# Vector-engine arithmetic and its semaphore waits in the second recurrent layer's step

A Trainium2 kernel in raw Bass, reviewed for correctness before it was run.

## The reference

~~~python
import numpy as np
import jax
import jax.numpy as jnp
def _softmax(x, axis=-1):
    return jax.nn.softmax(x, axis=axis)
def _gelu(x):
    return jax.nn.gelu(x, approximate=True)
def _silu(x):
    return jax.nn.silu(x)
def _sigmoid(x):
    return jax.nn.sigmoid(x)
def _layernorm(x, axis=-1, eps=1e-05):
    m = jnp.mean(x, axis=axis, keepdims=True)
    v = jnp.var(x, axis=axis, keepdims=True)
    return (x - m) / jnp.sqrt(v + eps)
def _scatter_add(tgt, idx, src, axis=0):
    return tgt.at[idx].add(src)
def _segment_sum(src, seg, n):
    return jax.ops.segment_sum(src, seg, n)
kernel_name = 'mk_cond_resid_d2_seqx_r2_667f55'
def setup_inputs(seed: int=0):
    np.random.seed(seed)
    _w = jnp.asarray
    def _rec_inputs():
        import jax
        import jax.numpy as jnp
        _rk = jax.random.key(seed)
        x = 0.0001044 + 1 * jax.random.normal(jax.random.fold_in(_rk, 1), (2, 2048, 512), jnp.float32)
        _lenS = 2048 - jax.random.randint(jax.random.fold_in(_rk, 7), (2,), 0, max(1, 2048 // 4) + 1, jnp.int32)
        _lenS2 = 2048 - jax.random.randint(jax.random.fold_in(_rk, 8), (2,), 0, max(1, 2048 // 4) + 1, jnp.int32)
        cond_1024 = 0.00141218 + 0.997886 * jax.random.normal(jax.random.fold_in(_rk, 11), (2, 512), jnp.float32)
        return (x, cond_1024)
    x, cond_1024 = _rec_inputs()
    def _L0_cond_setup():
        import jax, jax.numpy as jnp
        import numpy as np
        B, T, C = (64, 256, 512)
        key = jax.random.key(seed)
        ks = jax.random.split(key, 17)
        s_in = 1.0 / np.sqrt(C)
        def lin(kw, kb, fan_in):
            s = 1.0 / np.sqrt(fan_in)
            W = jax.random.uniform(kw, (C, fan_in), jnp.float32, -s, s)
            b = jax.random.uniform(kb, (C,), jnp.float32, -s, s)
            return (W, b)
        Wxz, bxz = lin(ks[0], ks[1], C)
        Whz, bhz = lin(ks[2], ks[3], C)
        Wxr, bxr = lin(ks[4], ks[5], C)
        Whr, bhr = lin(ks[6], ks[7], C)
        Wxh, bxh = lin(ks[8], ks[9], C)
        Whh, bhh = lin(ks[10], ks[11], C)
        Whq, bhq = lin(ks[12], ks[13], C)
        X = jax.random.normal(ks[14], (B, T, C), jnp.float32)
        h0 = jax.random.normal(ks[15], (B, C), jnp.float32)
        return {'X': X, 'h0': h0, 'Wxz': Wxz, 'bxz': bxz, 'Whz': Whz, 'bhz': bhz, 'Wxr': Wxr, 'bxr': bxr, 'Whr': Whr, 'bhr': bhr, 'Wxh': Wxh, 'bxh': bxh, 'Whh': Whh, 'bhh': bhh, 'Whq': Whq, 'bhq': bhq}
    _L0_cond_all = _L0_cond_setup()
    _L0_cond_in = {k: v for k, v in _L0_cond_all.items() if k in ('Wxz', 'bxz', 'Whz', 'bhz', 'Wxr', 'bxr', 'Whr', 'bhr', 'Wxh', 'bxh', 'Whh', 'bhh', 'Whq', 'bhq')}
    del _L0_cond_all
    def _L1_cond_setup():
        import jax, jax.numpy as jnp
        import numpy as np
        INPUT_DIM = 512
        LATENT_DIM = 512
        key = jax.random.key(seed)
        ks = jax.random.split(key, 8)
        B, T = (64, 256)
        concat_dim = INPUT_DIM + LATENT_DIM
        s = lambda fan_in: 1.0 / np.sqrt(fan_in)
        return {'x': jax.random.normal(ks[0], (B, T, INPUT_DIM), dtype=jnp.float32), 'h0': jax.random.normal(ks[1], (B, LATENT_DIM), dtype=jnp.float32), 'w_W': jax.random.uniform(ks[2], (concat_dim, 2 * LATENT_DIM), jnp.float32, -s(concat_dim), s(concat_dim)), 'w_b': jax.random.uniform(ks[3], (2 * LATENT_DIM,), jnp.float32, -s(concat_dim), s(concat_dim)), 'wx_W': jax.random.uniform(ks[4], (INPUT_DIM, LATENT_DIM), jnp.float32, -s(INPUT_DIM), s(INPUT_DIM)), 'wx_b': jax.random.uniform(ks[5], (LATENT_DIM,), jnp.float32, -s(INPUT_DIM), s(INPUT_DIM)), 'wh_W': jax.random.uniform(ks[6], (LATENT_DIM, LATENT_DIM), jnp.float32, -s(LATENT_DIM), s(LATENT_DIM)), 'wh_b': jax.random.uniform(ks[7], (LATENT_DIM,), jnp.float32, -s(LATENT_DIM), s(LATENT_DIM))}
    _L1_cond_all = _L1_cond_setup()
    _L1_cond_in = {k: v for k, v in _L1_cond_all.items() if k in ('w_W', 'w_b', 'wx_W', 'wx_b', 'wh_W', 'wh_b')}
    del _L1_cond_all
    return {'x': x, 'cond_1024': cond_1024, 'L0_cond_Wxz': _L0_cond_in['Wxz'], 'L0_cond_bxz': _L0_cond_in['bxz'], 'L0_cond_Whz': _L0_cond_in['Whz'], 'L0_cond_bhz': _L0_cond_in['bhz'], 'L0_cond_Wxr': _L0_cond_in['Wxr'], 'L0_cond_bxr': _L0_cond_in['bxr'], 'L0_cond_Whr': _L0_cond_in['Whr'], 'L0_cond_bhr': _L0_cond_in['bhr'], 'L0_cond_Wxh': _L0_cond_in['Wxh'], 'L0_cond_bxh': _L0_cond_in['bxh'], 'L0_cond_Whh': _L0_cond_in['Whh'], 'L0_cond_bhh': _L0_cond_in['bhh'], 'L0_cond_Whq': _L0_cond_in['Whq'], 'L0_cond_bhq': _L0_cond_in['bhq'], 'L1_cond_w_W': _L1_cond_in['w_W'], 'L1_cond_w_b': _L1_cond_in['w_b'], 'L1_cond_wx_W': _L1_cond_in['wx_W'], 'L1_cond_wx_b': _L1_cond_in['wx_b'], 'L1_cond_wh_W': _L1_cond_in['wh_W'], 'L1_cond_wh_b': _L1_cond_in['wh_b']}
def reference(x, cond_1024, L0_cond_Wxz, L0_cond_bxz, L0_cond_Whz, L0_cond_bhz, L0_cond_Wxr, L0_cond_bxr, L0_cond_Whr, L0_cond_bhr, L0_cond_Wxh, L0_cond_bxh, L0_cond_Whh, L0_cond_bhh, L0_cond_Whq, L0_cond_bhq, L1_cond_w_W, L1_cond_w_b, L1_cond_wx_W, L1_cond_wx_b, L1_cond_wh_W, L1_cond_wh_b):
    import jax
    import jax.numpy as jnp
    def _L0_cond_ref(X, h0, Wxz, bxz, Whz, bhz, Wxr, bxr, Whr, bhr, Wxh, bxh, Whh, bhh, Whq, bhq):
        import jax, jax.numpy as jnp
        import numpy as np
        B, T, C = (64, 256, 512)
        Xz = jnp.einsum('btc,hc->tbh', X, Wxz) + bxz
        Xr = jnp.einsum('btc,hc->tbh', X, Wxr) + bxr
        Xh = jnp.einsum('btc,hc->tbh', X, Wxh) + bxh
        def step(H, xs):
            xz, xr, xh = xs
            Z = jax.nn.sigmoid(xz + H @ Whz.T + bhz)
            R = jax.nn.sigmoid(xr + H @ Whr.T + bhr)
            H_tilda = jnp.tanh(xh + R * H @ Whh.T + bhh)
            H_new = Z * H + (1.0 - Z) * H_tilda
            Y = H_new @ Whq.T + bhq
            return (H_new, Y)
        _, Ys = jax.lax.scan(step, h0, (Xz, Xr, Xh))
        return jnp.transpose(Ys, (1, 0, 2))
    def _L1_cond_ref(x, h0, w_W, w_b, wx_W, wx_b, wh_W, wh_b):
        import jax, jax.numpy as jnp
        import numpy as np
        INPUT_DIM = 512
        LATENT_DIM = 512
        xT = jnp.swapaxes(x, 0, 1)
        def step(h, x_t):
            fused = jax.nn.sigmoid(jnp.concatenate([x_t, h], axis=-1) @ w_W + w_b)
            hidden_state, output_state = jnp.split(fused, 2, axis=-1)
            memory_state = x_t @ wx_W + wx_b + hidden_state * (h @ wh_W + wh_b)
            h_new = output_state * h + (1.0 - output_state) * jnp.tanh(memory_state)
            return (h_new, h_new)
        _, hs = jax.lax.scan(step, h0, xT)
        return jnp.swapaxes(hs, 0, 1)
    x = x + _L0_cond_ref(x, cond_1024, L0_cond_Wxz, L0_cond_bxz, L0_cond_Whz, L0_cond_bhz, L0_cond_Wxr, L0_cond_bxr, L0_cond_Whr, L0_cond_bhr, L0_cond_Wxh, L0_cond_bxh, L0_cond_Whh, L0_cond_bhh, L0_cond_Whq, L0_cond_bhq)
    x = x + _L1_cond_ref(x, cond_1024, L1_cond_w_W, L1_cond_w_b, L1_cond_wx_W, L1_cond_wx_b, L1_cond_wh_W, L1_cond_wh_b)
    return x
_drawn_inputs = setup_inputs
def setup_inputs(seed=0):
    import zlib
    import numpy as np
    out = dict(_drawn_inputs(seed))
    spreads = {}
    factors = {'cond_1024': 3.557,
     'L0_cond_bxz': 24.041,
     'L0_cond_Whz': 4.227,
     'L0_cond_bhz': 26.163,
     'L0_cond_Wxr': 8.0,
     'L0_cond_bxr': 200.0,
     'L0_cond_Whr': 8.0,
     'L0_cond_bhr': 200.0,
     'L0_cond_bxh': 4.403,
     'L0_cond_bhh': 4.351,
     'L1_cond_w_b': 25.599,
     'L1_cond_wx_b': 2.814,
     'L1_cond_wh_b': 5.718}
    for name, (base, spread) in spreads.items():
        noise = np.random.default_rng([zlib.crc32(name.encode()), seed]).standard_normal(out[name].shape)
        drawn = base * np.exp(spread * noise) if base else spread * noise
        out[name] = jnp.asarray(drawn.astype(out[name].dtype))
    for name, factor in factors.items():
        out[name] = (out[name] * factor).astype(out[name].dtype)
    return out
~~~

## The kernel before

This version passed the check below.

~~~python
import numpy as np
from contextlib import ExitStack
import concourse.bass as bass
from concourse import mybir
P = 128
Q = 32
G = P // Q
def gated_recurrences(nc: bass.Bass, x_t, h_init, w_x0, w_rz, w_h, w_y, w_x1, w_fow, bias, out_t):
    fp32 = mybir.dt.float32
    ALU = mybir.AluOpType
    ACT = mybir.ActivationFunctionType
    CHUNKS, _, J, TS, B = x_t.shape
    JB = J * B
    assert TS * B == Q and J * Q == P and CHUNKS >= 5
    Y_PRODUCTS = {0: 6, 1: 6, 2: 4}
    P0_PRODUCTS = {2: 1, 3: 3, 4: 2, 5: 3, 6: 2, 7: 3, 8: 2}
    P1_PRODUCTS = {9: 3, 10: 2, 11: 2, 12: 3, 13: 2, 14: 2, 15: 2}
    FOW_FIRST = 6
    assert all(sum(n.values()) == J * G for n in (Y_PRODUCTS, P0_PRODUCTS, P1_PRODUCTS))
    Y_TURN, P0_TURN, P1_TURN = 3, 9, 15
    X1_STEP = 4
    ctx = ExitStack()
    with ctx:
        def sb(name, shape):
            return ctx.enter_context(nc.sbuf_tensor(name, shape, fp32))
        def ps(name):
            return ctx.enter_context(nc.psum_tensor(name, [P, 512], fp32))
        def sem(name):
            return ctx.enter_context(nc.semaphore(name))
        wx0 = sb("wx0", [P, J, G, 3 * P])
        wrz = sb("wrz", [P, J, G, 2 * P])
        wh = sb("wh", [P, J, G, P])
        wy = sb("wy", [P, J, G, P])
        wx1 = sb("wx1", [P, J, G, 3 * P])
        wfow = sb("wfow", [P, J, G, 3 * P])
        biases = sb("biases", [P, 11, J])
        gate_bias0 = sb("gate_bias0", [P, 3, J])
        chunk_bias0 = sb("chunk_bias0", [P, 3 * J, Q])
        chunk_bias1 = sb("chunk_bias1", [P, 3 * J, Q])
        chunk_bias_y = sb("chunk_bias_y", [P, J, Q])
        hidden_bias = sb("hidden_bias", [P, J, B])
        h_first = sb("h_first", [P, J, B])
        x_in = sb("x_in", [P, J, Q])
        x_res = sb("x_res", [P, J, Q])
        h0_seq = sb("h0_seq", [P, J, Q])
        h0_last = sb("h0_last", [P, J, Q])
        y_t = sb("y_t", [P, J, Q])
        y_res = sb("y_res", [P, J, Q])
        x1 = sb("x1", [P, J, Q])
        x1_here = sb("x1_here", [P, J, Q])
        result = sb("result", [P, J, Q])
        next0 = sb("next0", [P, 3 * J, Q])
        next1 = sb("next1", [P, 3 * J, Q])
        proj0 = sb("proj0", [P, 3 * J, Q])
        proj1 = sb("proj1", [P, 3 * J, Q])
        h0 = sb("h0", [P, J, B])
        rz_t = sb("rz_t", [P, 2 * J, Q])
        h_t = sb("h_t", [P, J, Q])
        r_pre = sb("r_pre", [P, J, B])
        z_pre = sb("z_pre", [P, J, B])
        h_pre = sb("h_pre", [P, J, B])
        r = sb("r", [P, J, B])
        z = sb("z", [P, J, B])
        rh = sb("rh", [P, J, B])
        cand0 = sb("cand0", [P, J, B])
        kept0 = sb("kept0", [P, J, B])
        new0 = sb("new0", [P, J, B])
        h1 = sb("h1", [P, J, B])
        fow_t = sb("fow_t", [P, 3 * J, Q])
        f_pre = sb("f_pre", [P, J, B])
        o_pre = sb("o_pre", [P, J, B])
        f = sb("f", [P, J, B])
        o = sb("o", [P, J, B])
        hid = sb("hid", [P, J, B])
        gated = sb("gated", [P, J, B])
        mem = sb("mem", [P, J, B])
        cand1 = sb("cand1", [P, J, B])
        kept1 = sb("kept1", [P, J, B])
        new1 = sb("new1", [P, J, B])
        bank_rz, bank_h, bank_fow = ps("bank_rz"), ps("bank_h"), ps("bank_fow")
        bank_y, bank_p0, bank_p1 = ps("bank_y"), ps("bank_p0"), ps("bank_p1")
        consts_in = sem("consts_in")
        banks_cleared, biases_made = sem("banks_cleared"), sem("biases_made")
        x_in_loaded, x_res_loaded = sem("x_in_loaded"), sem("x_res_loaded")
        result_free = sem("result_free")
        y_mm, y_turned, y_res_done, x1_ready = sem("y_mm"), sem("y_turned"), sem("y_res_done"), sem("x1_ready")
        p0_mm, p0_turned, proj0_ready = sem("p0_mm"), sem("p0_turned"), sem("proj0_ready")
        p1_mm, p1_turned, proj1_ready = sem("p1_mm"), sem("p1_turned"), sem("proj1_ready")
        h0_last_ready, x1_here_ready = sem("h0_last_ready"), sem("x1_here_ready")
        rz_mm, h_mm = sem("rz_mm"), sem("h_mm")
        r_turned, r_summed, r_done = sem("r_turned"), sem("r_summed"), sem("r_done")
        z_turned, z_summed, z_done = sem("z_turned"), sem("z_summed"), sem("z_done")
        rh_done = sem("rh_done")
        h_turned, h_summed, cand0_done = sem("h_turned"), sem("h_summed"), sem("cand0_done")
        new0_done, h0_done, h0_kept = sem("new0_done"), sem("h0_done"), sem("h0_kept")
        fow_mm = sem("fow_mm")
        f_turned, f_summed, f_done = sem("f_turned"), sem("f_summed"), sem("f_done")
        o_turned, o_summed, o_done = sem("o_turned"), sem("o_summed"), sem("o_done")
        w_turned = sem("w_turned")
        hid_done, gated_done, mem_done = sem("hid_done"), sem("gated_done"), sem("mem_done")
        cand1_done, kept1_done, new1_done = sem("cand1_done"), sem("kept1_done"), sem("new1_done")
        h1_done, result_done = sem("h1_done"), sem("result_done")
        WEIGHTS = [(wx0, w_x0), (wrz, w_rz), (wh, w_h), (wy, w_y), (wx1, w_x1), (wfow, w_fow)]
        weights_in = [sem(f"{n}_in") for n in ("wx0", "wrz", "wh", "wy", "wx1", "wfow")]
        block = ctx.enter_context(nc.Block())
        def iterations(eng, body):
            body(0, True, False, False, True)
            body(1, True, False, True, True)
            with eng.Fori(2, CHUNKS) as c:
                body(c, True, True, True, True)
            body(CHUNKS, False, True, True, False)
            body(CHUNKS + 1, False, True, False, False)
        def turned(t, first, count):
            return t[:, first:first + count, 0:B]
        def columns(t, u, first=0, count=J):
            return t[:, first:first + count, u * B:(u + 1) * B]
        @block.sync
        def _(eng):
            def chunk_of(t, c):
                return t[bass.ds(c, 1)].rearrange("a p j t b -> p (a j) (t b)")
            eng.dma_start(x_in[:], chunk_of(x_t, 0)).then_inc(x_in_loaded, 16)
            eng.dma_start(biases[:], bias).then_inc(consts_in, 16)
            eng.dma_start(h_first[:], h_init).then_inc(consts_in, 16)
            eng.sem_inc(result_free, 16)
            for (to, of), there in zip(WEIGHTS, weights_in):
                eng.dma_start(to[:], of).then_inc(there, 16)
            eng.dma_start(x_res[:], chunk_of(x_t, 0)).then_inc(x_res_loaded, 16)
            def load_in(c, of):
                eng.wait_ge(p0_mm, c)
                eng.dma_start(x_in[:], chunk_of(x_t, of)).then_inc(x_in_loaded, 16)
            def load_res(c):
                eng.wait_ge(x1_ready, c)
                eng.dma_start(x_res[:], chunk_of(x_t, c)).then_inc(x_res_loaded, 16)
            def store(c):
                eng.wait_ge(result_done, (c + 1) * TS + 1)
                eng.dma_start(chunk_of(out_t, c), result[:]).then_inc(result_free, 16)
            load_in(1, 1)
            load_in(2, 2)
            load_res(1)
            load_in(3, 3)
            with eng.Fori(2, CHUNKS - 2) as c:
                load_res(c)
                load_in(c + 2, c + 2)
                store(c - 2)
            load_res(CHUNKS - 2)
            load_in(CHUNKS, CHUNKS - 1)
            store(CHUNKS - 4)
            load_res(CHUNKS - 1)
            for c in range(CHUNKS - 3, CHUNKS):
                store(c)
            eng.wait_ge(result_free, 16 * CHUNKS + 16)
            eng.wait_ge(x_in_loaded, 16 * CHUNKS + 16)
        @block.tensor
        def _(eng):
            BLOCKS = [(k, g) for k in range(J) for g in range(G)]
            def product(w, state, bank, blocks):
                rows, n = state.shape[2], w.shape[3]
                for k, g in blocks:
                    last = nc.tensor.matmul(bank[Q * g:Q * g + rows, 0:n], state[:, k, :], w[:, k, g, :],
                                            start=(k == 0), stop=(k == J - 1), skip_group_check=True)
                return last
            def part(counts, u):
                first = sum(n for v, n in counts.items() if v < u)
                n = counts.get(u, 0)
                return BLOCKS[first:first + n], n and first == 0, n and first + n == len(BLOCKS)
            def chunk_products(c, u, behind, ahead):
                blocks, begins, ends = part(Y_PRODUCTS, u)
                if behind and blocks:
                    if begins:
                        eng.wait_ge(h0_last_ready, c)
                    last = product(wy, h0_last, bank_y, blocks)
                    if ends:
                        last.then_inc(y_mm, 1)
                blocks, begins, ends = part(P0_PRODUCTS, u)
                if ahead and blocks:
                    if begins:
                        eng.wait_ge(x_in_loaded, (c + 2) * 16)
                    last = product(wx0, x_in, bank_p0, blocks)
                    if ends:
                        last.then_inc(p0_mm, 1)
                blocks, begins, ends = part(P1_PRODUCTS, u)
                if behind and blocks:
                    if begins:
                        eng.wait_ge(x1_ready, c)
                    last = product(wx1, x1, bank_p1, blocks)
                    if ends:
                        last.then_inc(p1_mm, 1)
            def iteration(c, layer0, layer1, behind, ahead):
                for there in weights_in[1:3] if not behind else weights_in[3:] if not layer1 else ():
                    eng.wait_ge(there, 16)
                for u in range(TS):
                    if layer0:
                        eng.wait_ge(h0_done, c * TS + (u + 1))
                        product(wrz, h0, bank_rz, BLOCKS).then_inc(rz_mm, 1)
                    chunk_products(c, u, behind, ahead)
                    if layer1:
                        eng.wait_ge(h1_done, (c - 2) * TS + (u + 1))
                        product(wfow, h1, bank_fow, BLOCKS[:FOW_FIRST])
                    if layer0:
                        eng.wait_ge(rh_done, c * TS + (u + 1))
                        product(wh, rh, bank_h, BLOCKS).then_inc(h_mm, 1)
                    if layer1:
                        product(wfow, h1, bank_fow, BLOCKS[FOW_FIRST:]).then_inc(fow_mm, 1)
            eng.wait_ge(weights_in[0], 16)
            eng.wait_ge(x_in_loaded, 16)
            product(wx0, x_in, bank_p0, BLOCKS).then_inc(p0_mm, 1)
            eng.wait_ge(banks_cleared, 3)
            iterations(eng, iteration)
        @block.scalar
        def _(eng):
            def iteration(c, layer0, layer1, behind, ahead):
                for u in range(TS):
                    if layer0:
                        step = c * TS + (u + 1)
                        eng.wait_ge(r_summed, step)
                        nc.scalar.activation(r[:], r_pre[:], ACT.Sigmoid).then_inc(r_done, 1)
                        eng.wait_ge(z_summed, step)
                        nc.scalar.activation(z[:], z_pre[:], ACT.Sigmoid).then_inc(z_done, 1)
                        eng.wait_ge(h_summed, step)
                        nc.scalar.activation(cand0[:], h_pre[:], ACT.Tanh).then_inc(cand0_done, 1)
                        eng.wait_ge(h0_done, step + 1)
                        nc.scalar.activation(columns(h0_seq, u), h0[:], ACT.Copy).then_inc(h0_kept, 1)
                        if u == TS - 1:
                            eng.wait_ge(h0_kept, step + 1)
                            nc.scalar.activation(h0_last[:], h0_seq[:], ACT.Copy).then_inc(h0_last_ready, 1)
                    if layer1:
                        step = (c - 2) * TS + (u + 1)
                        eng.wait_ge(f_summed, step)
                        nc.scalar.activation(f[:], f_pre[:], ACT.Sigmoid).then_inc(f_done, 1)
                        eng.wait_ge(o_summed, step)
                        nc.scalar.activation(o[:], o_pre[:], ACT.Sigmoid).then_inc(o_done, 1)
                        eng.wait_ge(mem_done, step)
                        nc.scalar.activation(cand1[:], mem[:], ACT.Tanh).then_inc(cand1_done, 1)
            eng.sem_inc(h0_kept, 1)
            iterations(eng, iteration)
        @block.vector
        def _(eng):
            def flat(t):
                return t.rearrange("p j c -> p (j c)")
            def turn(to, bank, first, count):
                return nc.vector.transpose(flat(to[:, first:first + count, :]), bank[:, first * Q:(first + count) * Q])
            def new_share(to, gate, candidate):
                return nc.vector.scalar_tensor_tensor(out=to[:], in0=gate[:], scalar=1.0, in1=candidate[:],
                                                      op0=ALU.subtract, op1=ALU.mult)
            def set_up():
                for bank in (bank_rz, bank_h, bank_fow):
                    nc.vector.memset(bank[:], 0.0).then_inc(banks_cleared, 1)
                eng.wait_ge(consts_in, 32)
                nc.vector.tensor_copy(h0[:], h_first[:]).then_inc(h0_done, 1)
                nc.vector.tensor_copy(h1[:], h_first[:]).then_inc(h1_done, 1)
                nc.vector.tensor_tensor(gate_bias0[:], biases[:, 0:3, :], biases[:, 3:6, :], ALU.add).then_inc(biases_made, 1)
                for to, of in ((chunk_bias_y, biases[:, 6, :]), (hidden_bias, biases[:, 10, :]),
                               (chunk_bias1, biases[:, 7:10, :].rearrange("p m j -> p (m j)"))):
                    nc.vector.tensor_copy(to[:], of.unsqueeze(2).to_broadcast(list(to.shape))).then_inc(biases_made, 1)
                eng.wait_ge(biases_made, 4)
                of = gate_bias0[:].rearrange("p m j -> p (m j)")
                nc.vector.tensor_copy(chunk_bias0[:], of.unsqueeze(2).to_broadcast([P, 3 * J, Q])).then_inc(biases_made, 1)
            def chunk_turns(c, u, behind, ahead):
                if behind and u == Y_TURN:
                    eng.wait_ge(y_mm, c)
                    turn(y_t, bank_y, 0, J).then_inc(y_turned, 1)
                if ahead and u == P0_TURN:
                    eng.wait_ge(p0_mm, c + 2)
                    turn(next0, bank_p0, 0, 3 * J).then_inc(p0_turned, 1)
                if behind and u == P1_TURN:
                    eng.wait_ge(p1_mm, c)
                    turn(next1, bank_p1, 0, 3 * J).then_inc(p1_turned, 1)
            def iteration(c, layer0, layer1, behind, ahead):
                for u in range(TS):
                    if layer0:
                        step = c * TS + (u + 1)
                        eng.wait_ge(rz_mm, step)
                        turn(rz_t, bank_rz, 0, J).then_inc(r_turned, 1)
                        eng.wait_ge(r_turned, step)
                        if u == 0:
                            eng.wait_ge(proj0_ready, c + 1)
                        nc.vector.tensor_tensor(r_pre[:], turned(rz_t, 0, J), columns(proj0, u), ALU.add).then_inc(r_summed, 1)
                        turn(rz_t, bank_rz, J, J).then_inc(z_turned, 1)
                        eng.wait_ge(r_done, step)
                        nc.vector.tensor_tensor(rh[:], r[:], h0[:], ALU.mult).then_inc(rh_done, 1)
                        eng.wait_ge(z_turned, step)
                        nc.vector.tensor_tensor(z_pre[:], turned(rz_t, J, J), columns(proj0, u, J), ALU.add).then_inc(z_summed, 1)
                        eng.wait_ge(z_done, step)
                        eng.wait_ge(h0_kept, step)
                        nc.vector.tensor_tensor(kept0[:], z[:], h0[:], ALU.mult)
                    chunk_turns(c, u, behind, ahead)
                    if layer0:
                        eng.wait_ge(h_mm, step)
                        turn(h_t, bank_h, 0, J).then_inc(h_turned, 1)
                        eng.wait_ge(h_turned, step)
                        nc.vector.tensor_tensor(h_pre[:], turned(h_t, 0, J), columns(proj0, u, 2 * J), ALU.add).then_inc(h_summed, 1)
                        eng.wait_ge(cand0_done, step)
                        new_share(new0, z, cand0).then_inc(new0_done, 1)
                        eng.wait_ge(new0_done, step)
                        nc.vector.tensor_tensor(h0[:], kept0[:], new0[:], ALU.subtract).then_inc(h0_done, 1)
                    if layer1:
                        step = (c - 2) * TS + (u + 1)
                        eng.wait_ge(fow_mm, step)
                        turn(fow_t, bank_fow, 0, J).then_inc(f_turned, 1)
                        turn(fow_t, bank_fow, 2 * J, J).then_inc(w_turned, 1)
                        eng.wait_ge(f_turned, step)
                        if u == 0:
                            eng.wait_ge(proj1_ready, c - 1)
                        nc.vector.tensor_tensor(f_pre[:], turned(fow_t, 0, J), columns(proj1, u), ALU.add).then_inc(f_summed, 1)
                        turn(fow_t, bank_fow, J, J).then_inc(o_turned, 1)
                        eng.wait_ge(w_turned, step)
                        nc.vector.tensor_tensor(hid[:], turned(fow_t, 2 * J, J), hidden_bias[:], ALU.add).then_inc(hid_done, 1)
                        eng.wait_ge(o_turned, step)
                        nc.vector.tensor_tensor(o_pre[:], turned(fow_t, J, J), columns(proj1, u, J), ALU.add).then_inc(o_summed, 1)
                        eng.wait_ge(hid_done, step)
                        eng.wait_ge(f_done, step)
                        nc.vector.tensor_tensor(gated[:], f[:], hid[:], ALU.mult).then_inc(gated_done, 1)
                        eng.wait_ge(gated_done, step)
                        nc.vector.tensor_tensor(mem[:], gated[:], columns(proj1, u, 2 * J), ALU.add).then_inc(mem_done, 1)
                        eng.wait_ge(o_done, step)
                        eng.wait_ge(result_done, step)
                        nc.vector.tensor_tensor(kept1[:], o[:], h1[:], ALU.mult).then_inc(kept1_done, 1)
                        eng.wait_ge(cand1_done, step)
                        new_share(new1, o, cand1).then_inc(new1_done, 1)
                        eng.wait_ge(new1_done, step)
                        eng.wait_ge(kept1_done, step)
                        nc.vector.tensor_tensor(h1[:], kept1[:], new1[:], ALU.subtract).then_inc(h1_done, 1)
            set_up()
            eng.wait_ge(p0_mm, 1)
            turn(next0, bank_p0, 0, 3 * J).then_inc(p0_turned, 1)
            iterations(eng, iteration)
        @block.gpsimd
        def _(eng):
            def fill_proj0(c):
                eng.wait_ge(p0_turned, c + 1)
                nc.gpsimd.tensor_tensor(proj0[:], next0[:], chunk_bias0[:], ALU.add).then_inc(proj0_ready, 1)
            def iteration(c, layer0, layer1, behind, ahead):
                for u in range(TS):
                    if layer0 and u == TS - 1:
                        eng.wait_ge(h_summed, (c + 1) * TS)
                        fill_proj0(c + 1)
                    if behind and u == X1_STEP:
                        eng.wait_ge(x_res_loaded, c * 16)
                        nc.gpsimd.tensor_tensor(y_res[:], x_res[:], chunk_bias_y[:], ALU.add).then_inc(y_res_done, 1)
                        eng.wait_ge(y_res_done, c)
                        eng.wait_ge(y_turned, c)
                        nc.gpsimd.tensor_tensor(x1[:], y_res[:], y_t[:], ALU.add).then_inc(x1_ready, 1)
                    if layer1:
                        if u == 0:
                            eng.wait_ge(result_free, (c - 1) * 16)
                            eng.wait_ge(x1_here_ready, c - 1)
                        eng.wait_ge(h1_done, (c - 2) * TS + (u + 2))
                        nc.gpsimd.tensor_tensor(columns(result, u), columns(x1_here, u), h1[:], ALU.add).then_inc(result_done, 1)
                if behind:
                    eng.wait_ge(p1_turned, c)
                    nc.gpsimd.tensor_tensor(proj1[:], next1[:], chunk_bias1[:], ALU.add).then_inc(proj1_ready, 1)
                    if layer1:
                        eng.wait_ge(result_done, (c - 1) * TS + 1)
                    nc.gpsimd.tensor_tensor(x1_here[:], y_res[:], y_t[:], ALU.add).then_inc(x1_here_ready, 1)
            eng.sem_inc(result_done, 1)
            eng.wait_ge(biases_made, 5)
            fill_proj0(0)
            iterations(eng, iteration)
TS = 16
def kernel(x, cond_1024, L0_cond_Wxz, L0_cond_bxz, L0_cond_Whz, L0_cond_bhz, L0_cond_Wxr, L0_cond_bxr,
           L0_cond_Whr, L0_cond_bhr, L0_cond_Wxh, L0_cond_bxh, L0_cond_Whh, L0_cond_bhh, L0_cond_Whq,
           L0_cond_bhq, L1_cond_w_W, L1_cond_w_b, L1_cond_wx_W, L1_cond_wx_b, L1_cond_wh_W, L1_cond_wh_b):
    import concourse.bacc as bacc
    from concourse.bass_utils import run_bass_kernel_spmd
    x = np.asarray(x)
    Bt, T, C = x.shape
    J = C // P
    def features(a, axis):
        a = np.moveaxis(np.asarray(a), axis, 0)
        rest = a.shape[1:]
        a = a.reshape(G, J, Q, *rest).swapaxes(1, 2).reshape(P, J, *rest)
        return a
    def streamed(*mats):
        rows = [features(m, 0).reshape(P, J, G, P) for m in mats]
        return np.ascontiguousarray(np.concatenate(rows, axis=3))
    w_W, w_b = np.asarray(L1_cond_w_W), np.asarray(L1_cond_w_b)
    t = [np.asarray(m).T for m in (L0_cond_Whr, L0_cond_Whz, L0_cond_Whh, L0_cond_Wxr, L0_cond_Wxz, L0_cond_Wxh, L0_cond_Whq)]
    bias = [L0_cond_bxr, L0_cond_bxz, L0_cond_bxh, L0_cond_bhr, L0_cond_bhz, L0_cond_bhh, L0_cond_bhq,
            w_b[:C], w_b[C:], L1_cond_wx_b, L1_cond_wh_b]
    arrays = {
        "x_t": np.ascontiguousarray(features(x, 2).reshape(P, J, Bt, T // TS, TS).transpose(3, 0, 1, 4, 2)),
        "h_init": np.ascontiguousarray(features(cond_1024, 1)),
        "w_x0": streamed(t[3], t[4], t[5]),
        "w_rz": streamed(t[0], t[1]),
        "w_h": streamed(t[2]),
        "w_y": streamed(t[6]),
        "w_x1": streamed(w_W[:C, :C], w_W[:C, C:], np.asarray(L1_cond_wx_W)),
        "w_fow": streamed(w_W[C:, :C], w_W[C:, C:], np.asarray(L1_cond_wh_W)),
        "bias": np.ascontiguousarray(np.stack([features(b, 0) for b in bias], axis=1)),
    }
    nc = bacc.Bacc("TRN2", target_bir_lowering=False, num_devices=1)
    args = [nc.dram_tensor(n, a.shape, mybir.dt.from_np(a.dtype), kind="ExternalInput").ap() for n, a in arrays.items()]
    out = nc.dram_tensor("out_t", arrays["x_t"].shape, mybir.dt.float32, kind="ExternalOutput").ap()
    gated_recurrences(nc, *args, out)
    r = run_bass_kernel_spmd(nc, [arrays], core_ids=[0])
    got = r.results[0]["out_t"]
    got = got.transpose(4, 0, 3, 1, 2).reshape(Bt, T, G, Q, J)
    return np.ascontiguousarray(got.transpose(0, 1, 2, 4, 3).reshape(Bt, T, C))
~~~

## The change

The kernel runs two gated recurrences in a software pipeline over chunks of 16 time steps, with layer 1 two chunks behind layer 0, and each engine has a hand-written program joined to the others by semaphores. In each layer 1 step the Vector engine turns the matmul bank, adds the input projections, forms `gated = f * hid` and `mem = gated + proj1`, and blends the new state after ScalarE's tanh. This version shortens the serial chain of that step. `gated` and `mem` are consecutive instructions in the Vector engine's own queue, so the step goes straight from the product to the sum.

~~~diff
--- before.py
+++ after.py
@@ -309,9 +309,8 @@
                         nc.vector.tensor_tensor(o_pre[:], turned(fow_t, J, J), columns(proj1, u, J), ALU.add).then_inc(o_summed, 1)
                         eng.wait_ge(hid_done, step)
                         eng.wait_ge(f_done, step)
                         nc.vector.tensor_tensor(gated[:], f[:], hid[:], ALU.mult).then_inc(gated_done, 1)
-                        eng.wait_ge(gated_done, step)
                         nc.vector.tensor_tensor(mem[:], gated[:], columns(proj1, u, 2 * J), ALU.add).then_inc(mem_done, 1)
                         eng.wait_ge(o_done, step)
                         eng.wait_ge(result_done, step)
                         nc.vector.tensor_tensor(kept1[:], o[:], h1[:], ALU.mult).then_inc(kept1_done, 1)
~~~

## The check

The check is the build for the chip, then a run in the instruction-level simulator with its race detector on. The run must end, and the outputs must be finite and agree with the reference within bounds. The ways it can end:

A. it passes
B. a data race: two accesses to the same memory (SBUF, PSUM or DRAM) that nothing orders, a PSUM bank conflict among them
C. a semaphore race: a wait that different increments can meet, or an increment or clear that is not ordered with a wait and can change what the wait sees
D. deadlock or hang: instructions wait on each other for ever, whether the build finds the cycle, the simulator stops, or the run times out
E. NaN or inf turns up in an output or on the way
F. wrong values: finite, but they differ from the reference by more than the check allows
G. a read of memory that was never written or still holds another tile's data, or an access out of bounds
H. the build refuses the kernel: no space, an operand or instruction that the hardware rules do not allow, or a check of the builder such as low-precision accumulation
I. the chip stops the program with an error

## The review, before the run

The edit touches only the Vector program in the `layer1` branch. It runs 16 steps per chunk over 2048 / 16 = 128 chunks, so 2048 times.

**`gated`, RAW.** The writer is `tensor_tensor(gated[:], f[:], hid[:], ALU.mult).then_inc(gated_done, 1)`. The reader is the next instruction, `tensor_tensor(mem[:], gated[:], columns(proj1, u, 2 * J), ALU.add)`. Both run on VectorE, with no wait and no other instruction between them.

The waits before the writer (`hid_done`, `f_done`) concern earlier work. The waits after the reader (`o_done`, `result_done`, `cand1_done`) come too late. `proj1_ready` is awaited earlier and only at u == 0. Nothing therefore makes the read of `gated` follow completion of its write.

Queue order does not close this. The Trainium skill's VectorE page says the drain after each DVE operation is not a visibility fence, and that a same-engine read-after-write without a semaphore was measured stale. Its example has a reader seeing the last 32 or so bf16 columns of the previous output stale. `gated` is `[P, J, B]` = 4 × 2 = 8 fp32 elements per partition, so there is no long stream to hide the latency. All operands start at partition 0, so the quadrant rule that holds back a DVE instruction gives no help.

On the first trip (step 1, c = 2) the old contents of `gated` were never written. Later trips would pick up the previous step's product.

**Does the kernel rely on unguarded RAW elsewhere?** It does not.
- `rz_t`, `h_t` and `fow_t` are read after `r_turned`, `z_turned`, `h_turned`, `f_turned`, `w_turned` and `o_turned`.
- `hid` is read after `hid_done`, `new0` after `new0_done`, `new1` and `kept1` after `new1_done` and `kept1_done`.
- `gate_bias0` is read after `biases_made` reaches 4. GpSimd waits `y_res_done` and ScalarE waits `h0_kept` for their own writes.
- `kept0` has no increment of its own. Its reader waits `h_turned` and `new0_done`, which later Vector instructions raise, so it is covered by in-order completion.

`gated` to `mem` is now the only producer and consumer pair on one engine with no such cover. `gated_done` is incremented and never awaited.

**Other effects of the edit, found safe.**
- `gated` WAR: the next write follows `wait_ge(cand1_done, step)`, and tanh waits `mem_done`, so the previous read has finished.
- `mem` to ScalarE: `mem_done` still rises once per step and `wait_ge(mem_done, step)` matches.
- `mem` overwrite: the next step's write follows this step's `cand1_done`.
- `o`, `h1` and `kept1`: still guarded by `o_done`, `result_done` and `kept1_done`.
- `proj1` overwrite: GpSimd has waited `h1_done` for the chunk's last step, which follows that step's `mem`.
- Counts: `gated_done` reaches 2048 with no waiter, so no wait can be starved and no deadlock is added.
- PSUM: the deleted line guards no bank. `fow_mm` and the chain through `h1_done` still separate turns from matmuls.
- Shapes, layouts, dtypes, DMAs and the host packing are unchanged from a passing version. Numerics are unchanged if the read is fresh.

**Least trusted place:** the adjacent `gated` and `mem` instructions. The race detector should report the read of `gated` against its unfinished write, on the first layer 1 step. If the detector treated one engine's queue as ordered, the values would be right and the check would pass. The discipline shown everywhere else in the kernel argues against that.

A 5%, B 90%, C 1%, D 0.5%, E 1%, F 1%, G 1%, H 0.4%, I 0.1%.

Forecast: B.

## The result

The version failed with a data race.

~~~text
RaceCondition: Single-core race (core 0)
READ(gated) without proper synchronization with prior op WRITE(gated) which is DVE instruction #352, but this READ is only synchronized with DVE instructions through #350.
Prior Instruction I-4311 : DVE TensorTensor wait:S[f_done]>=R[DVE_tmp_4294] out=[dt.float32@gated_set:[[8, 128], [1, 8]]] in=[dt.float32@f_set:[[8, 128], [1, 8]], dt.float32@hid_set:[[8, 128], [1, 8]]] op=AluOpType.mult  update:S[gated_done]++1
Current Instruction I-4312 : DVE TensorTensor out=[dt.float32@mem_set:[[8, 128], [1, 8]]] in=[dt.float32@gated_set:[[8, 128], [1, 8]], dt.float32@proj1_set+256:[[384, 128], [32, 4], [1, 2]]] op=AluOpType.add  update:S[mem_done]++1
~~~

## Why

**The fault.** The edit deletes `eng.wait_ge(gated_done, step)`. That line stood between `nc.vector.tensor_tensor(gated[:], f[:], hid[:], ALU.mult).then_inc(gated_done, 1)` and `nc.vector.tensor_tensor(mem[:], gated[:], columns(proj1, u, 2 * J), ALU.add)`. The second instruction reads all 8 elements per partition that the first has just been told to write. The tool shows this: `gated_set:[[8, 128], [1, 8]]` is the output of I-4311 and an input of I-4312, and I-4312 carries no wait.

**Where it strikes.** Counting the Vector engine's data instructions from 1 fits the tool's numbers exactly.
- `set_up` issues 10: three memsets, two state copies, one bias add, three broadcasts and one last broadcast. The first turn of `next0` makes 11.
- Each layer 0 step issues 10, so 16 steps issue 160. Iteration 0 adds one chunk turn (the `P0_TURN` one), which ends at 172. Iteration 1 adds three, which ends at 335.
- In iteration 2 at u = 0, layer 0 takes 336 to 345, and no chunk turn falls on u = 0.
- Layer 1 then issues the f turn (346), the w turn (347), `f_pre` (348), the o turn (349), `hid` (350), `o_pre` (351), `gated` (352) and `mem` (353).

So #352 is the `gated` product of the very first layer 1 step, in the first trip of the `Fori` loop. #350 is `hid`, which is what the last Vector-on-Vector wait, `eng.wait_ge(hid_done, step)`, vouches for. The wait on `f_done` reaches back only to `f_pre` (348), through `f_summed` and ScalarE. The knowledge carried into `mem` therefore stops at #350, while its input needs #352. That is the sentence in the message.

The detector did not take queue order on one engine as completion. The same file agrees: every other read of a fresh Vector result follows a wait on that result's semaphore or on a later Vector instruction's.

**The repair.** Put `eng.wait_ge(gated_done, step)` back between the two instructions. The result is the kernel before, which passed, and this line is the whole difference between the two. It is a cure and not a silencer. `gated_done` rises by one when the `gated` product of a step completes, and `step` is `(c - 2) * TS + (u + 1)`, so the wait for step n is met only by the n-th product.

The `then_inc(gated_done, 1)` was left in place, so nothing else need be restored. The waits on `o_done`, `result_done`, `cand1_done`, `new1_done` and `kept1_done` all come after the read and have no part in the fault.

**Not settled.** The run stopped at this report, so it does not show what values `mem` would have held or whether the output would have differed from the reference. It does not show how much time the wait costs. Placing independent Vector work between the two instructions in place of the wait was not run.

## On a chip

It can do harm on a chip: the Trainium skill's "VectorE: DVE Perf Modes" page reports that on trn2 a Vector instruction reading what the previous one wrote, with no semaphore between them, was measured to see stale data. The stale tail measured there was about 32 bf16 columns, and `gated` is only 8 fp32 elements per partition, so a wrong `mem` carried on through `h1` could follow. This exact pair of instructions was not run on a chip.

## The review in hindsight

The review forecast B and named the right pair. The deciding step was to look for anything that makes the read of `gated` follow completion of its write, and to find that the waits before the product "concern earlier work" and the waits after the sum "come too late". The tool's "only synchronized with DVE instructions through #350" says the same thing in numbers.

The survey of other producer and consumer pairs on one engine was useful too. It found no other read that relies on queue order alone, which was evidence against the one objection the review raised against itself; the tool's report settled it. Its prediction that the report would come on the first layer 1 step is borne out by counting instructions to #352. No real flaw appears; the review could have made that count itself and so named `hid` as the last instruction covered.

## What to carry to other kernels

When a wait between two instructions of one engine is removed, check whether the second reads what the first writes. Program order on VectorE does not make the result visible, and this simulator's race detector does not accept it. List the waits that precede the reader and find the newest instruction each one vouches for; if the producer is newer than all of them, no wait orders the read. A semaphore that is still incremented but no longer awaited is a quick sign that an ordering may have been lost.
